# RWKV mixing phase: the inversion of the read denominator goes from GpSimd to the vector engine, and its constant column leaves the weight pack

A Trainium2 kernel in raw Bass, reviewed for correctness before it was run.

## The reference

~~~python
import numpy as np
import jax
import jax.numpy as jnp
def _softmax(x, axis=-1):
    return jax.nn.softmax(x, axis=axis)
def _gelu(x):
    return jax.nn.gelu(x, approximate=True)
def _silu(x):
    return jax.nn.silu(x)
def _sigmoid(x):
    return jax.nn.sigmoid(x)
def _layernorm(x, axis=-1, eps=1e-05):
    m = jnp.mean(x, axis=axis, keepdims=True)
    v = jnp.var(x, axis=axis, keepdims=True)
    return (x - m) / jnp.sqrt(v + eps)
def _scatter_add(tgt, idx, src, axis=0):
    return tgt.at[idx].add(src)
def _segment_sum(src, seg, n):
    return jax.ops.segment_sum(src, seg, n)
kernel_name = 'mk_hybrid_d1_jaxref_r8_cfc63d'
def setup_inputs(seed: int=0):
    np.random.seed(seed)
    _w = jnp.asarray
    def _L0_attn_a_setup():
        import jax, jax.numpy as jnp
        import numpy as np
        B, T, C = (2, 256, 128)
        NH = 16
        HS = C // NH
        BD = max(HS // 4, 16)
        HORIZON = 64
        key = jax.random.key(seed)
        ks = jax.random.split(key, 10)
        s = 0.02
        return {'x': jax.random.normal(ks[0], (B, T, C), dtype=jnp.float32), 'W_disp': jax.random.normal(ks[1], (NH * BD, C), dtype=jnp.float32) * s, 'W_val': jax.random.normal(ks[2], (C, C), dtype=jnp.float32) * s, 'rel_pos_emb': jax.random.normal(ks[3], (HORIZON, BD), dtype=jnp.float32) * s, 'strain_fused_w': jax.random.normal(ks[4], (2 * BD, BD), dtype=jnp.float32) * s, 'strain_fused_b': jnp.zeros((2 * BD,), dtype=jnp.float32), 'pos_proj_w': jax.random.normal(ks[5], (BD, BD), dtype=jnp.float32) * s, 'bond_out_w': jax.random.normal(ks[6], (1, BD), dtype=jnp.float32) * s, 'damage_out_w': jax.random.normal(ks[7], (1, BD), dtype=jnp.float32) * s, 'damage_out_b': jnp.full((1,), -3.0, dtype=jnp.float32), 'c_proj_w': jax.random.normal(ks[8], (C, C), dtype=jnp.float32) * s}
    _L0_attn_a_in = _L0_attn_a_setup()
    def _L0_attn_b_setup():
        import jax, jax.numpy as jnp
        import numpy as np
        import math
        HIDDEN = 128
        NUM_LAYERS = 12
        LAYER_ID = 6
        BATCH = 8
        SEQ = 256
        NEG_INF = -1e+38
        def _wkv_full(k, v, w, u):
            B, T, H = k.shape
            kt = jnp.swapaxes(k, 0, 1)
            vt = jnp.swapaxes(v, 0, 1)
            def step(carry, kv):
                aa, bb, pp = carry
                k_t, v_t = kv
                ww = u + k_t
                p = jnp.maximum(pp, ww)
                e1 = jnp.exp(pp - p)
                e2 = jnp.exp(ww - p)
                wkv_t = (e1 * aa + e2 * v_t) / (e1 * bb + e2 + 1e-09)
                ww2 = w + pp
                p2 = jnp.maximum(ww2, k_t)
                e1b = jnp.exp(ww2 - p2)
                e2b = jnp.exp(k_t - p2)
                return ((e1b * aa + e2b * v_t, e1b * bb + e2b, p2), wkv_t)
            init = (jnp.zeros((B, H), k.dtype), jnp.zeros((B, H), k.dtype), jnp.full((B, H), NEG_INF, k.dtype))
            _, wkvs = jax.lax.scan(step, init, (kt, vt))
            return jnp.swapaxes(wkvs, 0, 1)
        key = jax.random.key(seed)
        ks = jax.random.split(key, 5)
        x = jax.random.normal(ks[0], (BATCH, SEQ, HIDDEN), dtype=jnp.float32)
        ratio_0_to_1 = LAYER_ID / max(NUM_LAYERS - 1, 1)
        h = np.arange(HIDDEN, dtype=np.float64)
        decay = -5.0 + 8.0 * (h / (HIDDEN - 1)) ** (0.7 + 1.3 * ratio_0_to_1)
        time_decay = jnp.asarray(decay, dtype=jnp.float32)
        time_first = jnp.full((HIDDEN,), math.log(0.3), dtype=jnp.float32)
        time_mix_k = jnp.full((1, 1, HIDDEN), 0.65, dtype=jnp.float32)
        time_mix_v = jnp.full((1, 1, HIDDEN), 0.45, dtype=jnp.float32)
        time_mix_r = jnp.full((1, 1, HIDDEN), 0.0, dtype=jnp.float32)
        scale = 0.02
        W_k = jax.random.normal(ks[1], (HIDDEN, HIDDEN), dtype=jnp.float32) * scale
        W_v = jax.random.normal(ks[2], (HIDDEN, HIDDEN), dtype=jnp.float32) * scale
        W_r = jax.random.normal(ks[3], (HIDDEN, HIDDEN), dtype=jnp.float32) * scale
        W_o = jax.random.normal(ks[4], (HIDDEN, HIDDEN), dtype=jnp.float32) * scale
        return {'x': x, 'time_decay': time_decay, 'time_first': time_first, 'time_mix_k': time_mix_k, 'time_mix_v': time_mix_v, 'time_mix_r': time_mix_r, 'W_k': W_k, 'W_v': W_v, 'W_r': W_r, 'W_o': W_o}
    _L0_attn_b_in = _L0_attn_b_setup()
    def _L0_ffn_setup():
        import jax, jax.numpy as jnp
        import numpy as np
        from jax import lax
        T, B, I, M, O = (32, 64, 128, 128, 128)
        def _xavier(key, shape):
            fan_out, fan_in = shape
            limit = float(np.sqrt(6.0 / (fan_in + fan_out)))
            return jax.random.uniform(key, shape, jnp.float32, -limit, limit)
        key = jax.random.key(seed)
        ks = jax.random.split(key, 9)
        x = jax.random.normal(ks[0], (T, B, I), jnp.float32)
        return {'x': x, 'wf': _xavier(ks[1], (M, I)), 'uf': _xavier(ks[2], (M, M)), 'bf': jnp.zeros((M,), jnp.float32), 'wi': _xavier(ks[3], (M, I)), 'ui': _xavier(ks[4], (M, M)), 'bi': jnp.zeros((M,), jnp.float32), 'wc': _xavier(ks[5], (M, I)), 'uc': _xavier(ks[6], (M, M)), 'bc': jnp.zeros((M,), jnp.float32), 'wo': _xavier(ks[7], (O, I)), 'uo': _xavier(ks[8], (O, M)), 'bo': jnp.zeros((O,), jnp.float32), 'in_c': jnp.zeros((M,), jnp.float32)}
    _L0_ffn_in = _L0_ffn_setup()
    _d = {'L0_attn_a_x': _L0_attn_a_in['x'], 'L0_attn_a_W_disp': _L0_attn_a_in['W_disp'], 'L0_attn_a_W_val': _L0_attn_a_in['W_val'], 'L0_attn_a_rel_pos_emb': _L0_attn_a_in['rel_pos_emb'], 'L0_attn_a_strain_fused_w': _L0_attn_a_in['strain_fused_w'], 'L0_attn_a_strain_fused_b': _L0_attn_a_in['strain_fused_b'], 'L0_attn_a_pos_proj_w': _L0_attn_a_in['pos_proj_w'], 'L0_attn_a_bond_out_w': _L0_attn_a_in['bond_out_w'], 'L0_attn_a_damage_out_w': _L0_attn_a_in['damage_out_w'], 'L0_attn_a_damage_out_b': _L0_attn_a_in['damage_out_b'], 'L0_attn_a_c_proj_w': _L0_attn_a_in['c_proj_w'], 'L0_attn_b_time_decay': _L0_attn_b_in['time_decay'], 'L0_attn_b_time_first': _L0_attn_b_in['time_first'], 'L0_attn_b_time_mix_k': _L0_attn_b_in['time_mix_k'], 'L0_attn_b_time_mix_v': _L0_attn_b_in['time_mix_v'], 'L0_attn_b_time_mix_r': _L0_attn_b_in['time_mix_r'], 'L0_attn_b_W_k': _L0_attn_b_in['W_k'], 'L0_attn_b_W_v': _L0_attn_b_in['W_v'], 'L0_attn_b_W_r': _L0_attn_b_in['W_r'], 'L0_attn_b_W_o': _L0_attn_b_in['W_o'], 'L0_ffn_wf': _L0_ffn_in['wf'], 'L0_ffn_uf': _L0_ffn_in['uf'], 'L0_ffn_bf': _L0_ffn_in['bf'], 'L0_ffn_wi': _L0_ffn_in['wi'], 'L0_ffn_ui': _L0_ffn_in['ui'], 'L0_ffn_bi': _L0_ffn_in['bi'], 'L0_ffn_wc': _L0_ffn_in['wc'], 'L0_ffn_uc': _L0_ffn_in['uc'], 'L0_ffn_bc': _L0_ffn_in['bc'], 'L0_ffn_wo': _L0_ffn_in['wo'], 'L0_ffn_uo': _L0_ffn_in['uo'], 'L0_ffn_bo': _L0_ffn_in['bo'], 'L0_ffn_in_c': _L0_ffn_in['in_c']}
    _x0 = _d['L0_attn_a_x']
    _d['L0_attn_a_x'] = jax.random.normal(jax.random.fold_in(jax.random.key(seed), 1), (8, 512, 128), dtype=_x0.dtype)
    del _x0
    return _d
def reference(L0_attn_a_x, L0_attn_a_W_disp, L0_attn_a_W_val, L0_attn_a_rel_pos_emb, L0_attn_a_strain_fused_w, L0_attn_a_strain_fused_b, L0_attn_a_pos_proj_w, L0_attn_a_bond_out_w, L0_attn_a_damage_out_w, L0_attn_a_damage_out_b, L0_attn_a_c_proj_w, L0_attn_b_time_decay, L0_attn_b_time_first, L0_attn_b_time_mix_k, L0_attn_b_time_mix_v, L0_attn_b_time_mix_r, L0_attn_b_W_k, L0_attn_b_W_v, L0_attn_b_W_r, L0_attn_b_W_o, L0_ffn_wf, L0_ffn_uf, L0_ffn_bf, L0_ffn_wi, L0_ffn_ui, L0_ffn_bi, L0_ffn_wc, L0_ffn_uc, L0_ffn_bc, L0_ffn_wo, L0_ffn_uo, L0_ffn_bo, L0_ffn_in_c):
    def _L0_attn_a_ref(x, W_disp, W_val, rel_pos_emb, strain_fused_w, strain_fused_b, pos_proj_w, bond_out_w, damage_out_w, damage_out_b, c_proj_w):
        import jax, jax.numpy as jnp
        import numpy as np
        B, T, C = (2, 256, 128)
        NH = 16
        HS = C // NH
        BD = max(HS // 4, 16)
        HORIZON = 64
        Bx, Tx, Cx = x.shape
        delta = min(HORIZON, Tx)
        gelu = lambda t: jax.nn.gelu(t, approximate=False)
        disp = (x @ W_disp.T).reshape(Bx, Tx, NH, BD).transpose(0, 2, 1, 3)
        val = (x @ W_val.T).reshape(Bx, Tx, NH, HS).transpose(0, 2, 1, 3)
        pad = ((0, 0), (0, 0), (delta - 1, 0), (0, 0))
        idx = jnp.arange(Tx)[:, None] + jnp.arange(delta)[None, :]
        disp_win = jnp.pad(disp, pad)[:, :, idx, :]
        strain = disp_win - disp[:, :, :, None, :]
        fused = strain @ strain_fused_w.T + strain_fused_b
        bond_feats, damage_feats = (fused[..., :BD], fused[..., BD:])
        pos_feat = rel_pos_emb[:delta] @ pos_proj_w.T
        bond_logits = (gelu(bond_feats + pos_feat) @ bond_out_w.T)[..., 0]
        damage = jax.nn.sigmoid((gelu(damage_feats) @ damage_out_w.T)[..., 0] + damage_out_b)
        logits = bond_logits - damage * 10.0
        cmask = jnp.arange(Tx)[:, None] - delta + 1 + jnp.arange(delta)[None, :] >= 0
        logits = jnp.where(cmask, logits, -jnp.inf)
        weights = jax.nn.softmax(logits, axis=-1)
        val_win = jnp.pad(val, pad)[:, :, idx, :]
        out = jnp.einsum('bhtw,bhtwd->bhtd', weights, val_win)
        out = out.transpose(0, 2, 1, 3).reshape(Bx, Tx, Cx)
        return out @ c_proj_w.T
    def _L0_attn_b_ref(x, time_decay, time_first, time_mix_k, time_mix_v, time_mix_r, W_k, W_v, W_r, W_o):
        import jax, jax.numpy as jnp
        import numpy as np
        import math
        HIDDEN = 128
        NUM_LAYERS = 12
        LAYER_ID = 6
        BATCH = 8
        SEQ = 256
        NEG_INF = -1e+38
        def _wkv_full(k, v, w, u):
            B, T, H = k.shape
            kt = jnp.swapaxes(k, 0, 1)
            vt = jnp.swapaxes(v, 0, 1)
            def step(carry, kv):
                aa, bb, pp = carry
                k_t, v_t = kv
                ww = u + k_t
                p = jnp.maximum(pp, ww)
                e1 = jnp.exp(pp - p)
                e2 = jnp.exp(ww - p)
                wkv_t = (e1 * aa + e2 * v_t) / (e1 * bb + e2 + 1e-09)
                ww2 = w + pp
                p2 = jnp.maximum(ww2, k_t)
                e1b = jnp.exp(ww2 - p2)
                e2b = jnp.exp(k_t - p2)
                return ((e1b * aa + e2b * v_t, e1b * bb + e2b, p2), wkv_t)
            init = (jnp.zeros((B, H), k.dtype), jnp.zeros((B, H), k.dtype), jnp.full((B, H), NEG_INF, k.dtype))
            _, wkvs = jax.lax.scan(step, init, (kt, vt))
            return jnp.swapaxes(wkvs, 0, 1)
        x_prev = jnp.pad(x[:, :-1, :], ((0, 0), (1, 0), (0, 0)))
        xk = x * time_mix_k + x_prev * (1.0 - time_mix_k)
        xv = x * time_mix_v + x_prev * (1.0 - time_mix_v)
        xr = x * time_mix_r + x_prev * (1.0 - time_mix_r)
        k = jnp.einsum('bth,oh->bto', xk, W_k)
        v = jnp.einsum('bth,oh->bto', xv, W_v)
        r = jax.nn.sigmoid(jnp.einsum('bth,oh->bto', xr, W_r))
        wkv = _wkv_full(k, v, time_decay, time_first)
        out = jnp.einsum('bth,oh->bto', r * wkv, W_o)
        return out
    def _L0_ffn_ref(x, wf, uf, bf, wi, ui, bi, wc, uc, bc, wo, uo, bo, in_c):
        import jax, jax.numpy as jnp
        import numpy as np
        from jax import lax
        T, B, I, M, O = (32, 64, 128, 128, 128)
        def _xavier(key, shape):
            fan_out, fan_in = shape
            limit = float(np.sqrt(6.0 / (fan_in + fan_out)))
            return jax.random.uniform(key, shape, jnp.float32, -limit, limit)
        batch = x.shape[1]
        c0 = jnp.broadcast_to(in_c, (batch, in_c.shape[0]))
        def step(c, xt):
            ft = jax.nn.sigmoid(xt @ wf.T + c @ uf.T + bf)
            it = jax.nn.sigmoid(xt @ wi.T + c @ ui.T + bi)
            gt = jnp.tanh(xt @ wc.T + c @ uc.T + bc)
            c = ft * c + it * gt
            return (c, None)
        c_final, _ = lax.scan(step, c0, x)
        h = jnp.tanh(jnp.einsum('tbi,oi->tbo', x, wo) + c_final @ uo.T + bo)
        return h
    x = L0_attn_a_x
    x = x + _L0_attn_a_ref(_layernorm(x, axis=-1), L0_attn_a_W_disp, L0_attn_a_W_val, L0_attn_a_rel_pos_emb, L0_attn_a_strain_fused_w, L0_attn_a_strain_fused_b, L0_attn_a_pos_proj_w, L0_attn_a_bond_out_w, L0_attn_a_damage_out_w, L0_attn_a_damage_out_b, L0_attn_a_c_proj_w)
    x = x + _L0_ffn_ref(_layernorm(x, axis=-1), L0_ffn_wf, L0_ffn_uf, L0_ffn_bf, L0_ffn_wi, L0_ffn_ui, L0_ffn_bi, L0_ffn_wc, L0_ffn_uc, L0_ffn_bc, L0_ffn_wo, L0_ffn_uo, L0_ffn_bo, L0_ffn_in_c)
    x = x + _L0_attn_b_ref(_layernorm(x, axis=-1), L0_attn_b_time_decay, L0_attn_b_time_first, L0_attn_b_time_mix_k, L0_attn_b_time_mix_v, L0_attn_b_time_mix_r, L0_attn_b_W_k, L0_attn_b_W_v, L0_attn_b_W_r, L0_attn_b_W_o)
    x = x + _L0_ffn_ref(_layernorm(x, axis=-1), L0_ffn_wf, L0_ffn_uf, L0_ffn_bf, L0_ffn_wi, L0_ffn_ui, L0_ffn_bi, L0_ffn_wc, L0_ffn_uc, L0_ffn_bc, L0_ffn_wo, L0_ffn_uo, L0_ffn_bo, L0_ffn_in_c)
    return x
_drawn_inputs = setup_inputs
def setup_inputs(seed=0):
    import zlib
    import numpy as np
    out = dict(_drawn_inputs(seed))
    spreads = {'L0_attn_a_strain_fused_b': (0.0, 0.8),
     'L0_attn_b_time_first': (-1.2039728164672852, 0.6),
     'L0_attn_b_time_mix_k': (0.6499999761581421, 0.6),
     'L0_attn_b_time_mix_v': (0.44999998807907104, 0.6),
     'L0_attn_b_time_mix_r': (0.0, 0.8),
     'L0_ffn_bf': (0.0, 0.498),
     'L0_ffn_bi': (0.0, 0.47),
     'L0_ffn_bc': (0.0, 0.1),
     'L0_ffn_bo': (0.0, 0.1),
     'L0_ffn_in_c': (0.0, 0.794)}
    factors = {'L0_attn_a_W_disp': 8.0,
     'L0_attn_a_W_val': 6.78,
     'L0_attn_a_rel_pos_emb': 8.0,
     'L0_attn_a_strain_fused_w': 8.0,
     'L0_attn_a_pos_proj_w': 24.048,
     'L0_attn_a_bond_out_w': 8.0,
     'L0_attn_a_damage_out_w': 8.0,
     'L0_attn_a_c_proj_w': 6.824,
     'L0_attn_b_time_decay': 6.869,
     'L0_attn_b_W_k': 8.0,
     'L0_attn_b_W_v': 5.242,
     'L0_attn_b_W_r': 8.0,
     'L0_attn_b_W_o': 5.173}
    for name, (base, spread) in spreads.items():
        noise = np.random.default_rng([zlib.crc32(name.encode()), seed]).standard_normal(out[name].shape)
        drawn = base * np.exp(spread * noise) if base else spread * noise
        out[name] = jnp.asarray(drawn.astype(out[name].dtype))
    for name, factor in factors.items():
        out[name] = (out[name] * factor).astype(out[name].dtype)
    return out
~~~

## The kernel before

This version passed the check below.

Parts that the change does not touch are left out, as marked.

~~~python
from contextlib import ExitStack
import concourse.bass as bass
from concourse import mybir
F32 = mybir.dt.float32
BF16 = mybir.dt.bfloat16
ALU = mybir.AluOpType
ACT = mybir.ActivationFunctionType
AX_X = mybir.AxisListType.X
C = 128
B, T = 8, 512
NH, HS, BD = 16, 8, 16
W = 64
HU, BU = 4, 4
NF = 2 * BD
HG, BG = NH // HU, B // BU
UNITS = HG * BG
LQ = 4
NQ = W // LQ
SLOTS = W
TC = T // W
ND = 4
PAD = W
TP = T + PAD
MASKED = -1.0e38
NEG_INF = -1.0e38
EPS = 1.0e-5
TANH, COMBINE, MAXIMUM, SHIFT = 12, 15, 19, 23
EXPONENT = 28
TOTAL, NORMALISE = 31, 32
TURN, TURN_OUT = 35, 38
WEIGH, WEIGH_OUT = (52, 53, 56, 57), (55, 56, 59, 60)
PROJECT, ADD = (54, 55, 58, 59), (57, 58, 61, 62)
VALUES, VALUES_OUT = 2, 6
NEXT_G = 48
NEXT_ORDER = (3, 2, 1, 0)
def share_differences():
    shares, vector, gpsimd = [], 0.0, 0.0
    for s in range(SLOTS):
        vector += 1.8 * (COMBINE <= s < SHIFT + 4 or TOTAL <= s < TOTAL + 4)
        vector += (s % LQ == 3) + (TURN_OUT <= s < TURN_OUT + 16) + (s in WEIGH_OUT) + (s in ADD)
        gpsimd += 3.6 * (s in range(NORMALISE, NORMALISE + 8, 2))
        n = 2 if vector + (BU - 1) > gpsimd + 3.0 else 1
        vector, gpsimd = vector + BU - n, gpsimd + 2.05 * n
        shares.append(n)
    return shares
POOL_BATCHES = share_differences()
NWIN = BU * TC
_COLS = [
    ("ident", 128), ("mean_w", 1), ("centre_w", 128), ("ones_w", 128), ("minus_half", 4), ("minus_one", 1), ("headmask", 128), ("fusedT", 128), ("disp", HG * 128),
    ("posT", 128), ("relT", W), ("place", LQ * 32), ("valT", 128),
    ("wf", 128), ("uf", 128), ("wi", 128), ("ui", 128), ("wc", 128), ("uc", 128), ("wo", 128), ("uo", 128),
    ("rk", 128), ("rv", 128), ("rr", 128), ("ro", 128),
    ("strain_b", 1), ("out_w", 1), ("damage_b", 1),
    ("bf", 1), ("bi", 1), ("bc", 1), ("bo", 1), ("c0", 1),
    ("td", 1), ("tf", 1), ("mk", 1), ("mv", 1), ("mr", 1),
    ("mask_place", 128), ("mask_rows", PAD + T),
]
COL, WIDTH = {}, 0
for _name, _n in _COLS:
    COL[_name] = (WIDTH, WIDTH + _n)
    WIDTH += _n
def program(nc, xT_dram, pack_dram, cp_dram, out_dram):
    logit_dram = nc.dram_tensor("logit_scratch", (UNITS, BU * 2 * HU, TC, W, W), F32, kind="Internal").ap()
    value_dram = nc.dram_tensor("value_scratch", (UNITS, C, NWIN, HU * HS), F32, kind="Internal").ap()
    with ExitStack() as ctx:
        def sb(name, shape, dt=F32):
            return ctx.enter_context(nc.sbuf_tensor(name, shape, dt))
        def sem(name):
            return ctx.enter_context(nc.semaphore(name))
        x = sb("residual", [128, B, T])
        xn = sb("xn", [128, B, TP])
        pack = sb("weights", [128, WIDTH])
        table = sb("table", [128, BU, TP])
        diff = sb("diff", [128, ND, BU, T])
        gelu = sb("gelu", [128, 2, BU, T])
        band = sb("band", [128, 3 * W - 1, W])
        side = sb("side", [128, 2 * W * W])
        value = sb("value", [128, NWIN, HU * HS])
        stage = sb("stage", [128, 2, T])
        attn = sb("attn", [128, 2, T])
        comb = sb("comb", [128, HG, 128])
        comb_u = sb("comb_u", [128, 128])
        cproj_u = sb("cproj_u", [128, 128])
        blockW = sb("blockW", [HU * BD, 128])
        posb = sb("posb", [128, W])
        outw = sb("outw", [128, LQ, 32])
        half_db = sb("half_db", [128, 1])
        mask_sel = sb("mask_sel", [LQ, 128], BF16)
        mask_rows = sb("mask_rows", [LQ, PAD + T], BF16)
        stat = sb("stat", [128, 3, W])
        psum = ctx.enter_context(nc.psum_tensor("psum", [128, 8, 512], F32))
        self_ps = psum[:, 0:BU, :]
        logit_ps = psum[:, 4:6, :]
        turn_ps = psum[:, 6:8, :]
        damage = side[:, 0:W * W].rearrange("p (w i) -> p w i", w=W)
        bandT = side[:, :].rearrange("p (i r) -> p i r", r=128)
        wpart = band[:, W:2 * W, :]
        def col(name, rows=128):
            a, b = COL[name]
            return pack[0:rows, a:b]
        s_load = sem("inputs_loaded")
        s_setup_v = sem("setup_by_vector")
        s_setup_p = sem("setup_by_gpsimd")
        s_setup_t = sem("setup_by_tensor")
        areas = {
            "band": [band[:, :, :].rearrange("p a b -> p (a b)"), 0],
            "side": [side[:, :], 0],
            "diff": [diff[:, :, :, :].rearrange("p a b t -> p (a b t)"), 0],
            "gelu": [gelu[:, :, :, :].rearrange("p a b t -> p (a b t)"), 0],
            "table": [table[:, :, :].rearrange("p b t -> p (b t)"), 0],
        }
        def scratch(width, area):
            flat, at = areas[area]
            areas[area][1] = at + width
            return flat[:, at:at + width]
        norm_buffers = {
            "square": [scratch(T, "gelu") for _ in range(4)], "spread": [scratch(T, "gelu") for _ in range(4)],
            "diagonal": [scratch(T, "diff") for _ in range(4)], "small": [scratch(8, "diff") for _ in range(4)],
        }
        with nc.Block() as block:
            @block.sync
            def _(sp):
# ... lines 123 to 132 left out
            def _(dve):
                dve.wait_ge(s_load, 32)
                dve.tensor_tensor(blockW[:, :], col("fusedT", HU * BD), col("headmask", HU * BD),
                                  ALU.mult).then_inc(s_setup_v, 1)
                dve.tensor_scalar(outw[:, :, :].rearrange("p l m -> p (l m)"), col("place"), col("out_w"), None,
# ... lines 138 to 147 left out
            def _(pe):
                pe.wait_ge(s_load, 32)
                pe.wait_ge(s_setup_v, 1)
                a = COL["disp"][0]
                for g in range(HG):
                    pe.matmul(psum[:, 4, g * 128:(g + 1) * 128], pack[0:HU * BD, a + g * 128:a + (g + 1) * 128],
                              blockW[:, :], start=True, stop=True)
# ... lines 155 to 163 left out
class Norm:
# ... lines 165 to 177 left out
    def centre(self, pe, b):
        pe.matmul(self.x_bank(b), self.m["col"]("centre_w"), self.m["x"][:, b, :],
                  start=True, stop=True).then_inc(self.centred, 1)
    def square(self, act, b):
        act.wait_ge(self.centred, b + 1)
        act.activation(self.set("square", b), self.x_bank(b), ACT.Square).then_inc(self.squared, 1)
    def sums(self, pe, b):
        pe.wait_ge(self.squared, b + 1)
        for k in range(T // 128):
            mm = pe.matmul(self.y_bank(b)[:, k:k + 1], self.set("square", b)[:, k * 128:(k + 1) * 128],
                           self.m["col"]("mean_w")[:, 0:1], start=True, stop=True)
        mm.then_inc(self.summed, 1)
    def guard(self, dve, b):
# ... lines 191 to 193 left out
    def root(self, pool, b):
        pool.wait_ge(self.guarded, b + 1)
        pool.tensor_tensor(self.set("small", b)[:, 4:8], self.set("small", b)[:, 0:4],
                           self.m["col"]("minus_half"), ALU.pow).then_inc(self.rooted, 1)
    def diag(self, dve, b):
        dve.wait_ge(self.rooted, b + 1)
        dve.tensor_tensor(self.set("diagonal", b).rearrange("p (k m) -> p k m", m=128),
                          self.m["col"]("ident").unsqueeze(1).broadcast_to([128, 4, 128]),
                          self.set("small", b)[:, 4:8].unsqueeze(2).broadcast_to([128, 4, 128]),
                          ALU.mult).then_inc(self.diagonal, 1)
    def spread_out(self, pe, b):
        pe.wait_ge(self.diagonal, b + 1)
        pe.matmul(self.y_bank(b), self.m["col"]("ones_w"), self.set("diagonal", b),
                  start=True, stop=True).then_inc(self.spread, 1)
    def fetch(self, act, b):
# ... lines 209 to 249 left out
def attention(nc, sem, m):
# ... lines 251 to 289 left out
    with nc.Block() as block:
        @block.tensor
        def _(pe):
            def unit(u, produce, consume, first=False):
                def turn(g):
# ... lines 295 to 297 left out
                    for k in range(4):
                        i = 4 * g + k
                        mm = pe.transpose(turn_ps[:, g % 2, k * 128:(k + 1) * 128],
                                          band[:, W - 1 - i:3 * W - 1 - i, i], col("ident"))
                    mm.then_inc(turned, 1)
                def weigh(b):
# ... lines 304 to 326 left out
                def own_columns(v, b):
                    pe.matmul(self_ps[:, b, :], comb_u[:, :],
                              xn[:, bass.ds((v // HG) % BG * BU + b, 1), PAD:].rearrange("p a t -> p (a t)"),
                              start=True, stop=True).then_inc(self_ready, 1)
                if first:
# ... lines 332 to 393 left out
        def _(dve):
            def unit(u, produce, consume, first=False):
# ... lines 396 to 400 left out
                def softmax(s):
# ... lines 402 to 414 left out
                    if step == SHIFT:
                        dve.wait_ge(maxed, 4 * (u - 1) + c + 1)
                        dve.tensor_tensor(v, v, mx.unsqueeze(1).broadcast_to([128, W, ci]),
                                          ALU.subtract).then_inc(shifted, 1)
                    if step == TOTAL:
# ... lines 420 to 430 left out
                def add(b):
                    dve.wait_ge(projected, 4 * (u - 1) + b + 1)
                    xb = x[:, bass.ds(((u - 1) // HG) * BU + b, 1), :].rearrange("p a t -> p (a t)")
                    dve.tensor_tensor(xb, xb, turn_ps[:, b % 2, :], ALU.add).then_inc(added, 1)
                def values_out_(g):
                    dve.wait_ge(values_done, g + 1)
                    if g >= 2:
                        dve.wait_ge(values_stored[g % 2], 16 * HG * (g // 2))
                    dve.tensor_copy(vstage[:, g % 2, :], turn_ps[:, g % 2, :]).then_inc(values_out, 1)
                if produce:
# ... lines 441 to 449 left out
                for s in range(SLOTS):
# ... lines 451 to 464 left out
                    if produce and s == NEXT_G - ND:
                        dve.tensor_copy(comb_u[:, :], comb[:, bass.ds((u + 1) % HG, 1), :].rearrange(
                            "p a m -> p (a m)")).then_inc(comb_ready, 1)
                    if consume:
# ... lines 469 to 481 left out
        def _(pool):
            def unit(u, produce, consume, first=False):
                for s in range(SLOTS):
# ... lines 485 to 493 left out
                    if consume and NORMALISE <= s < NORMALISE + 8 and (s - NORMALISE) % 2 == 0:
                        c = (s - NORMALISE) // 2
                        v = chunk(wpart, c)
                        pool.wait_ge(recip_done, 4 * (u - 1) + c + 1)
                        pool.tensor_tensor(v, v, stat[:, 2, c * ci:(c + 1) * ci].unsqueeze(1).broadcast_to(
                            [128, W, ci]), ALU.mult).then_inc(probs, 1)
            unit(0, True, False, first=True)
# ... lines 501 to 504 left out
        def _(sp):
            def unit(u, produce, consume, first=False):
# ... lines 507 to 523 left out
                def weights():
                    sp.dma_start(cproj_u[:, :], cp_dram[bass.ds((u - 1) % HG, 1), :, :].rearrange(
                        "a p m -> (a p) m")).then_inc(unit_weights, 16)
                    sp.dma_start(value[:, :, :], value_dram[bass.ds(u - 1, 1), :, :, :].rearrange(
                        "a p n d -> (a p) n d")).then_inc(unit_weights, 16)
                def store_values(g):
                    sp.wait_ge(values_out, g + 1)
                    bg, n0 = (4 * g) // NWIN, (4 * g) % NWIN
                    for hg in range(HG):
                        src = vstage[:, g % 2, :].rearrange("p (k n) -> p k n", k=4)[:, :, hg * 32:(hg + 1) * 32]
                        sp.dma_start(value_dram[bg * HG + hg, :, n0:n0 + 4, :], src).then_inc(
                            values_stored[g % 2], 16)
                for q in range(NQ):
# ... lines 537 to 547 left out
                if first:
                    for k in range(2):
                        sp.wait_ge(values_stored[k], 16 * HG * 8)
            unit(0, True, False, first=True)
            with sp.Fori(1, UNITS) as u:
# ... lines 553 to 556 left out
class FeedForwardBuffers:
# ... lines 558 to 569 left out
    def prepare(self, dve, col):
# ... lines 571 to 576 left out
        for s in (self.state[0], self.state2[0]):
            dve.tensor_scalar(s, col("c0").broadcast_to([128, T]), 2.0, None, ALU.mult).then_inc(self.ready, 1)
        dve.wait_ge(self.ready, self.READY)
def norm_and_gates(m, ff, tag, state, out_dram=None):
# ... lines 581 to 588 left out
    HALF = T // 2
    AHEAD = 2
# ... lines 591 to 656 left out
                            act.wait_ge(stepped, 2 * (b - 1) + k + 1)
                        act.activation(ff.gates[g][:, h], zbank[k][g], ACT.Tanh, bias=ff.bias[:, g:g + 1],
                                       scale=0.5 if g < 2 else 1.0).then_inc(gated, 1)
                    if b + AHEAD < B:
                        if k == 0:
                            norm.square(act, b + AHEAD)
                        else:
                            norm.fetch(act, b + AHEAD)
            if out_dram is not None:
                for b in range(B):
                    act.wait_ge(out_z, b + 1)
                    if b >= 2:
                        act.wait_ge(out_added, b - 1)
                    act.activation(ff.out[b % 2], psum[:, 4 + b % 4, :], ACT.Tanh,
                                   bias=col("bo")).then_inc(out_tanh, 1)
        @block.gpsimd
        def _(pool):
            for b in range(B):
                norm.root(pool, b)
        @block.vector
        def _(dve):
            if out_dram is None:
                ff.prepare(dve, col)
            for b in range(AHEAD):
                norm.guard(dve, b)
            for b in range(AHEAD):
                norm.diag(dve, b)
            for b in range(AHEAD):
                norm.scale(dve, b)
            for b in range(B):
                for k in range(2):
                    h = slice(k * HALF, (k + 1) * HALF)
                    dve.wait_ge(gated, 6 * b + 3 * k + 1)
                    dve.scalar_tensor_tensor(ff.prod[0][:, h], ff.gates[0][:, h], 1.0, state[b % 2][:, h],
                                             ALU.add, ALU.mult).then_inc(prods, 1)
                    dve.wait_ge(gated, 6 * b + 3 * k + 3)
                    dve.scalar_tensor_tensor(ff.prod[1][:, h], ff.gates[1][:, h], 1.0, ff.gates[2][:, h],
                                             ALU.add, ALU.mult).then_inc(prods, 1)
                    dve.wait_ge(prods, 4 * b + 2 * k + 2)
                    dve.scalar_tensor_tensor(state[(b + 1) % 2][:, h], ff.prod[0][:, h], 0.5,
                                             ff.prod[1][:, h], ALU.mult, ALU.add).then_inc(stepped, 1)
                    if b + AHEAD < B:
                        if k == 0:
                            norm.guard(dve, b + AHEAD)
                        else:
                            norm.diag(dve, b + AHEAD)
                            norm.scale(dve, b + AHEAD)
            if out_dram is None:
                dve.wait_ge(stepped, 2 * B)
            else:
                for b in range(B):
                    dve.wait_ge(out_tanh, b + 1)
                    dve.tensor_tensor(x[:, b, :], x[:, b, :], ff.out[b % 2], ALU.add).then_inc(out_added, 1)
        if out_dram is not None:
            @block.sync
            def _(sp):
                for b in range(B):
                    sp.wait_ge(out_added, b + 1)
                    sp.dma_start(out_dram[:, b, :], x[:, b, :]).then_inc(stored, 16)
                sp.wait_ge(stored, 16 * B)
def output_norm_and_mix(m, ff):
    nc, sem, psum, x, xn, col, scratch = (m[k] for k in ("nc", "sem", "psum", "x", "xn", "col", "scratch"))
    def two(area, width=T):
        return [scratch(width, area) for _ in range(2)]
    delta, v_sb, gate = two("side"), two("side"), two("side")
    mixed = [scratch(T, "side") for _ in range(3)]
    pp, aa, bb = two("side", T + 1), two("side", T + 1), two("side", T + 1)
    d1, d2 = scratch(T, "band"), scratch(T, "band")
    e1b, e2b, e1, e2 = two("band"), two("band"), two("band"), two("band")
    ev, part = scratch(T, "diff"), two("diff")
    den, num = two("diff"), two("diff")
    h_ps, x3, stats, k_ps, v_ps, r_ps, o_ps = (psum[:, k, :] for k in range(7))
    norm = Norm(m, "norm3", lambda b: x3, lambda b: stats, 2)
    minus_one = col("minus_one").broadcast_to([128, T])
    init = sem("mix_buffers_initialised")
    hz, h_done, h_added = sem("h_z"), sem("h_tanh"), sem("h_added")
    delta_done = sem("mix_delta")
    mixed_done = sem("mix_mixed")
    k_done, v_done, r_done = sem("mix_k"), sem("mix_v"), sem("mix_r")
    v_copied, gate_done = sem("mix_v_copied"), sem("mix_gate_tanh")
    maximum = sem("mix_running_maximum")
    d1_done, d2_done = sem("mix_d1"), sem("mix_d2")
    args_b, args_r = sem("mix_carry_arguments"), sem("mix_read_arguments")
    exp_b, exp_r = sem("mix_carry_weights"), sem("mix_read_weights")
    ev_done, aa_done, bb_done = sem("mix_ev"), sem("mix_aa"), sem("mix_bb")
    part0_done, part1_done = sem("mix_e2_v"), sem("mix_e1_aa")
    num_done = sem("mix_numerator")
    den_done = sem("mix_denominator")
    inverted = sem("mix_denominator_inverted")
    ratio, gated = sem("mix_ratio"), sem("mix_gated")
    out_done, out_added = sem("mix_out"), sem("mix_out_added")
    def turns():
        for j in range(B + 4):
            yield tuple(j - age if 0 <= j - age < B else None for age in range(5))
    with nc.Block() as block:
        @block.tensor
        def _(pe):
            for b0, b1, b2, b3, b4 in turns():
                if b0 is not None:
                    b = b0
                    if b:
                        pe.wait_ge(h_done, b)
                    pe.matmul(h_ps, col("wo"), xn[:, b, PAD:], start=True, stop=False)
                    pe.matmul(h_ps, ff.rec[3], ff.state[B % 2], start=False, stop=True).then_inc(hz, 1)
                    pe.wait_ge(h_added, b + 1)
                    if b:
                        pe.wait_ge(norm.scaled, b)
                    norm.centre(pe, b)
                    norm.sums(pe, b)
                if b1 is not None:
                    b = b1
                    pe.wait_ge(mixed_done, 3 * b + 1)
                    if b:
                        pe.wait_ge(d2_done, b)
                    pe.matmul(k_ps, col("rk"), mixed[0], start=True, stop=True).then_inc(k_done, 1)
                    pe.wait_ge(mixed_done, 3 * b + 2)
                    if b:
                        pe.wait_ge(v_copied, b)
                    pe.matmul(v_ps, col("rv"), mixed[1], start=True, stop=True).then_inc(v_done, 1)
                if b0 is not None:
                    norm.spread_out(pe, b0)
                if b1 is not None:
                    b = b1
                    pe.wait_ge(mixed_done, 3 * b + 3)
                    if b:
                        pe.wait_ge(gate_done, b)
                    pe.matmul(r_ps, col("rr"), mixed[2], start=True, stop=True).then_inc(r_done, 1)
                if b3 is not None:
                    b = b3
                    pe.wait_ge(gated, b + 1)
                    if b:
                        pe.wait_ge(out_added, b)
                    pe.matmul(o_ps, ff.ro, gate[b % 2], start=True, stop=True).then_inc(out_done, 1)
        @block.scalar
        def _(act):
            for b0, b1, b2, b3, b4 in turns():
                if b2 is not None:
                    b, k = b2, b2 % 2
                    act.wait_ge(d2_done, b + 1)
                    if b >= 2:
                        act.wait_ge(part1_done, b - 1)
                        act.wait_ge(den_done, 2 * (b - 1))
                    act.activation(e1[k], d2, ACT.Relu).then_inc(args_r, 1)
                    act.activation(e2[k], d2, ACT.Relu, scale=-1.0).then_inc(args_r, 1)
                if b0 is not None:
                    b = b0
                    act.wait_ge(hz, b + 1)
                    if b >= 2:
                        act.wait_ge(h_added, b - 1)
                    act.activation(ff.out[b % 2], h_ps, ACT.Tanh, bias=col("bo")).then_inc(h_done, 1)
                if b2 is not None:
                    b, k = b2, b2 % 2
                    for n, t in enumerate((e1, e2)):
                        act.wait_ge(args_r, 2 * b + n + 1)
                        act.activation(t[k], t[k], ACT.Exp, scale=-1.0).then_inc(exp_r, 1)
                    act.wait_ge(r_done, b + 1)
                    if b >= 2:
                        act.wait_ge(out_done, b - 1)
                    act.activation(gate[k], r_ps, ACT.Tanh, scale=0.5).then_inc(gate_done, 1)
                if b0 is not None:
                    norm.square(act, b0)
                if b1 is not None:
                    b, k = b1, b1 % 2
                    act.wait_ge(v_done, b + 1)
                    if b >= 2:
                        act.wait_ge(part0_done, b - 1)
                    act.copy(v_sb[k], v_ps).then_inc(v_copied, 1)
                if b0 is not None:
                    norm.fetch(act, b0)
                if b1 is not None:
                    b, k = b1, b1 % 2
                    act.wait_ge(d1_done, b + 1)
                    if b >= 2:
                        act.wait_ge(aa_done, b - 1)
                    act.activation(e1b[k], d1, ACT.Relu, scale=-1.0).then_inc(args_b, 1)
                    act.activation(e2b[k], d1, ACT.Relu).then_inc(args_b, 1)
                    for n, t in enumerate((e1b, e2b)):
                        act.wait_ge(args_b, 2 * b + n + 1)
                        act.activation(t[k], t[k], ACT.Exp, scale=-1.0).then_inc(exp_b, 1)
        @block.gpsimd
        def _(pool):
            for k in range(2):
                pool.memset(pp[k][:, 0:1], NEG_INF).then_inc(init, 1)
                pool.memset(aa[k][:, 0:1], 0.0).then_inc(init, 1)
                pool.memset(bb[k][:, 0:1], 0.0).then_inc(init, 1)
            pool.wait_ge(init, 6)
            for b0, b1, b2, b3, b4 in turns():
                if b2 is not None:
                    b, k = b2, b2 % 2
                    pool.wait_ge(exp_b, 2 * b + 2)
                    pool.wait_ge(v_copied, b + 1)
                    if b:
                        pool.wait_ge(aa_done, b)
                    pool.tensor_tensor(ev, e2b[k], v_sb[k], ALU.mult).then_inc(ev_done, 1)
                if b0 is not None:
                    b = b0
                    pool.wait_ge(h_done, b + 1)
                    pool.tensor_tensor(x[:, b, :], x[:, b, :], ff.out[b % 2], ALU.add).then_inc(h_added, 1)
                if b2 is not None:
                    b, k = b2, b2 % 2
                    pool.wait_ge(exp_r, 2 * b + 2)
                    if b:
                        pool.wait_ge(num_done, b)
                    pool.tensor_tensor(part[0], e2[k], v_sb[k], ALU.mult).then_inc(part0_done, 1)
                    pool.wait_ge(aa_done, b + 1)
                    pool.tensor_tensor(part[1], e1[k], aa[k][:, 0:T], ALU.mult).then_inc(part1_done, 1)
                if b0 is not None:
                    norm.root(pool, b0)
                if b2 is not None:
                    b, k = b2, b2 % 2
                    pool.wait_ge(den_done, 2 * b + 2)
                    pool.tensor_tensor(den[k], den[k], minus_one, ALU.pow).then_inc(inverted, 1)
                    pool.wait_ge(part0_done, b + 1)
                    pool.wait_ge(part1_done, b + 1)
                    if b >= 2:
                        pool.wait_ge(gated, b - 1)
                    pool.tensor_tensor(num[k], part[0], part[1], ALU.add).then_inc(num_done, 1)
                if b0 is not None:
                    b = b0
                    pool.wait_ge(norm.scaled, b + 1)
                    if b >= 2:
                        pool.wait_ge(mixed_done, 3 * (b - 1))
                    pool.tensor_tensor(delta[b % 2], xn[:, b, PAD:], xn[:, b, PAD - 1:TP - 1],
                                       ALU.subtract).then_inc(delta_done, 1)
        @block.vector
        def _(dve):
            dve.wait_ge(init, 6)
            for b0, b1, b2, b3, b4 in turns():
                if b3 is not None:
                    b, k = b3, b3 % 2
                    dve.wait_ge(num_done, b + 1)
                    dve.wait_ge(inverted, b + 1)
                    dve.tensor_tensor(num[k], num[k], den[k], ALU.mult).then_inc(ratio, 1)
                if b1 is not None:
                    b = b1
                    dve.wait_ge(delta_done, b + 1)
                    for n, (name, read) in enumerate((("mk", k_done), ("mv", v_done), ("mr", r_done))):
                        if b:
                            dve.wait_ge(read, b)
                        dve.scalar_tensor_tensor(mixed[n], delta[b % 2], col(name), xn[:, b, PAD - 1:TP - 1],
                                                 ALU.mult, ALU.add).then_inc(mixed_done, 1)
                if b2 is not None:
                    b, k = b2, b2 % 2
                    dve.wait_ge(exp_b, 2 * b + 2)
                    dve.tensor_tensor_scan(bb[k][:, 1:T + 1], e1b[k], e2b[k], 0.0, ALU.mult,
                                           ALU.add).then_inc(bb_done, 1)
                    dve.wait_ge(ev_done, b + 1)
                    if b >= 2:
                        dve.wait_ge(part1_done, b - 1)
                    dve.tensor_tensor_scan(aa[k][:, 1:T + 1], e1b[k], ev, 0.0, ALU.mult,
                                           ALU.add).then_inc(aa_done, 1)
                    dve.wait_ge(exp_r, 2 * b + 2)
                    dve.wait_ge(bb_done, b + 1)
                    dve.tensor_tensor(den[k], e1[k], bb[k][:, 0:T], ALU.mult).then_inc(den_done, 1)
                    dve.wait_ge(den_done, 2 * b + 1)
                    dve.scalar_tensor_tensor(den[k], e2[k], 1.0e-9, den[k], ALU.add, ALU.add).then_inc(den_done, 1)
                if b0 is not None:
                    norm.guard(dve, b0)
                if b3 is not None:
                    b, k = b3, b3 % 2
                    dve.wait_ge(ratio, b + 1)
                    dve.wait_ge(gate_done, b + 1)
                    dve.scalar_tensor_tensor(gate[k], gate[k], 1.0, num[k], ALU.add, ALU.mult).then_inc(gated, 1)
                if b4 is not None:
                    b = b4
                    dve.wait_ge(out_done, b + 1)
                    dve.tensor_tensor(x[:, b, :], x[:, b, :], o_ps, ALU.add).then_inc(out_added, 1)
                if b0 is not None:
                    norm.diag(dve, b0)
                if b1 is not None:
                    b, k = b1, b1 % 2
                    old, new = pp[k][:, 0:T], pp[k][:, 1:T + 1]
                    dve.wait_ge(k_done, b + 1)
                    dve.tensor_tensor_scan(new, col("td").broadcast_to([128, T]), k_ps, NEG_INF, ALU.add,
                                           ALU.max).then_inc(maximum, 1)
                    dve.wait_ge(maximum, b + 1)
                    if b:
                        dve.wait_ge(args_b, 2 * b)
                    dve.scalar_tensor_tensor(d1, old, col("td"), k_ps, ALU.add, ALU.subtract).then_inc(d1_done, 1)
                if b0 is not None:
                    norm.scale(dve, b0)
                if b1 is not None:
                    b, k = b1, b1 % 2
                    if b:
                        dve.wait_ge(args_r, 2 * b)
                    dve.scalar_tensor_tensor(d2, k_ps, col("tf"), pp[k][:, 0:T], ALU.add,
                                             ALU.subtract).then_inc(d2_done, 1)
            dve.wait_ge(out_added, B)
def kernel(**inputs):
    import numpy as np
    import concourse.bacc as bacc
    from concourse.bass_utils import run_bass_kernel_spmd as run
    A = {k: np.asarray(v) for k, v in inputs.items()}
    a = {k[len("L0_attn_a_"):]: v for k, v in A.items() if k.startswith("L0_attn_a_")}
    r = {k[len("L0_attn_b_"):]: v for k, v in A.items() if k.startswith("L0_attn_b_")}
    f = {k[len("L0_ffn_"):]: v for k, v in A.items() if k.startswith("L0_ffn_")}
    headmask = np.kron(np.eye(HU, dtype=np.float32), np.ones((BD, NF), np.float32))
    place = np.zeros((HU, 2, BD, LQ, 2, HU, LQ), np.float32)
    for h in range(HU):
        for kind in range(2):
            for lag in range(LQ):
                place[h, kind, :, lag, kind, h, LQ - 1 - lag] = 1.0
    mask_place = np.zeros((LQ, BU, 2, HU, LQ), np.float32)
    mask_rows = np.zeros((LQ, PAD + T), np.float32)
    for w in range(LQ):
        mask_place[w, :, 0, :, w] = 1.0
        mask_rows[w, :PAD + LQ - 1 - w] = MASKED
    def columns(v, n=1):
        return np.tile(np.asarray(v).reshape(-1, 1), (n, 1))
    parts = {
        "ident": np.eye(128, dtype=np.float32),
        "mean_w": np.full((128, 1), 1.0 / C, np.float32),
        "centre_w": np.eye(128, dtype=np.float32) - np.float32(1.0 / C),
        "ones_w": np.ones((128, 128), np.float32),
        "minus_half": np.full((128, 4), -0.5, np.float32),
        "minus_one": np.full((128, 1), -1.0, np.float32),
        "headmask": headmask,
        "fusedT": np.tile(a["strain_fused_w"].T, (HU, HU)),
        "disp": a["W_disp"].reshape(HG, HU * BD, C).transpose(1, 0, 2).reshape(HU * BD, HG * C),
        "posT": np.tile(np.concatenate([a["pos_proj_w"].T, np.zeros((BD, BD), np.float32)], 1), (1, HU)),
        "relT": a["rel_pos_emb"][::-1].T,
        "place": place.reshape(128, LQ * 32),
        "valT": a["W_val"].T,
        "wf": f["wf"].T, "uf": f["uf"].T, "wi": f["wi"].T, "ui": f["ui"].T,
        "wc": f["wc"].T, "uc": f["uc"].T, "wo": f["wo"].T, "uo": f["uo"].T,
        "rk": r["W_k"].T, "rv": r["W_v"].T, "rr": r["W_r"].T, "ro": r["W_o"].T,
        "strain_b": columns(a["strain_fused_b"], HU),
        "out_w": columns(np.concatenate([a["bond_out_w"][0], a["damage_out_w"][0]]), HU),
        "damage_b": columns(a["damage_out_b"], 128),
        "bf": columns(f["bf"]), "bi": columns(f["bi"]), "bc": columns(f["bc"]), "bo": columns(f["bo"]),
        "c0": columns(f["in_c"]),
        "td": columns(r["time_decay"]), "tf": columns(r["time_first"]),
        "mk": columns(r["time_mix_k"]), "mv": columns(r["time_mix_v"]), "mr": columns(r["time_mix_r"]),
        "mask_place": mask_place.reshape(LQ, 128), "mask_rows": mask_rows,
    }
    pack = np.zeros((128, WIDTH), np.float32)
    for name, part in parts.items():
        lo, hi = COL[name]
        pack[:part.shape[0], lo:hi] = part
    cp = np.zeros((HG, HU, 32, C), np.float32)
    cp[:, :, :HS, :] = a["c_proj_w"].T.reshape(HG, HU, HS, C)
    xT = np.ascontiguousarray(a["x"].transpose(2, 0, 1))
    nc = bacc.Bacc("TRN2", target_bir_lowering=False, num_devices=1)
    arrays = {"xT": xT, "pack": pack, "cp": cp.reshape(HG, 128, C)}
    args = [nc.dram_tensor(k, v.shape, mybir.dt.from_np(v.dtype), kind="ExternalInput").ap()
            for k, v in arrays.items()]
    args.append(nc.dram_tensor("outT", (128, B, T), F32, kind="ExternalOutput").ap())
    program(nc, *args)
    res = run(nc, [arrays], core_ids=[0])
    return np.ascontiguousarray(res.results[0]["outT"].transpose(1, 2, 0))
~~~

## The change

The time-mix phase divides a numerator by a denominator for each batch. GpSimd used to invert the denominator with `ALU.pow` against a broadcast column of minus ones. The vector engine now does it with one `dve.reciprocal`, placed after the next norm's guard so that it fills time there. GpSimd loses a full-width pass and a wait on the vector engine, and the `minus_one` column leaves `_COLS` and `parts`.

~~~diff
--- before.py
+++ after.py
@@ -45,9 +45,9 @@
     return shares
 POOL_BATCHES = share_differences()
 NWIN = BU * TC
 _COLS = [
-    ("ident", 128), ("mean_w", 1), ("centre_w", 128), ("ones_w", 128), ("minus_half", 4), ("minus_one", 1), ("headmask", 128), ("fusedT", 128), ("disp", HG * 128),
+    ("ident", 128), ("mean_w", 1), ("centre_w", 128), ("ones_w", 128), ("minus_half", 4), ("headmask", 128), ("fusedT", 128), ("disp", HG * 128),
     ("posT", 128), ("relT", W), ("place", LQ * 32), ("valT", 128),
     ("wf", 128), ("uf", 128), ("wi", 128), ("ui", 128), ("wc", 128), ("uc", 128), ("wo", 128), ("uo", 128),
     ("rk", 128), ("rv", 128), ("rr", 128), ("ro", 128),
     ("strain_b", 1), ("out_w", 1), ("damage_b", 1),
@@ -726,9 +726,8 @@
     ev, part = scratch(T, "diff"), two("diff")
     den, num = two("diff"), two("diff")
     h_ps, x3, stats, k_ps, v_ps, r_ps, o_ps = (psum[:, k, :] for k in range(7))
     norm = Norm(m, "norm3", lambda b: x3, lambda b: stats, 2)
-    minus_one = col("minus_one").broadcast_to([128, T])
     init = sem("mix_buffers_initialised")
     hz, h_done, h_added = sem("h_z"), sem("h_tanh"), sem("h_added")
     delta_done = sem("mix_delta")
     mixed_done = sem("mix_mixed")
@@ -863,10 +862,8 @@
                 if b0 is not None:
                     norm.root(pool, b0)
                 if b2 is not None:
                     b, k = b2, b2 % 2
-                    pool.wait_ge(den_done, 2 * b + 2)
-                    pool.tensor_tensor(den[k], den[k], minus_one, ALU.pow).then_inc(inverted, 1)
                     pool.wait_ge(part0_done, b + 1)
                     pool.wait_ge(part1_done, b + 1)
                     if b >= 2:
                         pool.wait_ge(gated, b - 1)
@@ -911,8 +908,12 @@
                     dve.wait_ge(den_done, 2 * b + 1)
                     dve.scalar_tensor_tensor(den[k], e2[k], 1.0e-9, den[k], ALU.add, ALU.add).then_inc(den_done, 1)
                 if b0 is not None:
                     norm.guard(dve, b0)
+                if b2 is not None:
+                    b, k = b2, b2 % 2
+                    dve.wait_ge(den_done, 2 * b + 2)
+                    dve.reciprocal(den[k], den[k]).then_inc(inverted, 1)
                 if b3 is not None:
                     b, k = b3, b3 % 2
                     dve.wait_ge(ratio, b + 1)
                     dve.wait_ge(gate_done, b + 1)
@@ -968,9 +969,8 @@
         "mean_w": np.full((128, 1), 1.0 / C, np.float32),
         "centre_w": np.eye(128, dtype=np.float32) - np.float32(1.0 / C),
         "ones_w": np.ones((128, 128), np.float32),
         "minus_half": np.full((128, 4), -0.5, np.float32),
-        "minus_one": np.full((128, 1), -1.0, np.float32),
         "headmask": headmask,
         "fusedT": np.tile(a["strain_fused_w"].T, (HU, HU)),
         "disp": a["W_disp"].reshape(HG, HU * BD, C).transpose(1, 0, 2).reshape(HU * BD, HG * C),
         "posT": np.tile(np.concatenate([a["pos_proj_w"].T, np.zeros((BD, BD), np.float32)], 1), (1, HU)),
~~~

## The check

The check is the build for the chip, then a run in the instruction-level simulator with its race detector on. The run must end, and the outputs must be finite and agree with the reference within bounds. The ways it can end:

A. it passes
B. a data race: two accesses to the same memory (SBUF, PSUM or DRAM) that nothing orders, a PSUM bank conflict among them
C. a semaphore race: a wait that different increments can meet, or an increment or clear that is not ordered with a wait and can change what the wait sees
D. deadlock or hang: instructions wait on each other for ever, whether the build finds the cycle, the simulator stops, or the run times out
E. NaN or inf turns up in an output or on the way
F. wrong values: finite, but they differ from the reference by more than the check allows
G. a read of memory that was never written or still holds another tile's data, or an access out of bounds
H. the build refuses the kernel: no space, an operand or instruction that the hardware rules do not allow, or a check of the builder such as low-precision accumulation
I. the chip stops the program with an error

## The review, before the run

**`den[k]`, the buffer that changes hands.** Every writer and reader is now on the vector engine.
- In the turn with b2 = b, the first product raises `den_done` to 2b+1. The in-place add waits for that and raises it to 2b+2.
- The new line waits with `dve.wait_ge(den_done, 2 * b + 2)` before `dve.reciprocal(den[k], den[k])`. The same-engine read after write is therefore held by a semaphore.
- In the next turn, b3 = b waits with `dve.wait_ge(inverted, b + 1)` before `num * den`.
- `den[k]` is next written for b+2, one turn after that ratio. The gate step in between waits with `dve.wait_ge(ratio, b + 1)`, so the reuse is ordered.

**`inverted`.** It has one incrementer, and it rises once per b2, eight times in all. Batch b is inverted in turn b+2 and waited for at the start of turn b+3, when exactly b+1 increments have been issued. The increment precedes its wait in the same instruction stream, so no cycle can form. For b = 7 these are turns 9 and 10, inside the 12 turns of `turns()`.

**What GpSimd loses with its `den_done` wait.** Each later GpSimd write needs its own order.
- `num[k]` waits for `gated, b - 1`. That covers the last vector read, at batch b-2 with the same parity.
- `part[0]` and `part[1]` follow the wait for `num_done, b`.
- `ev` waits for `aa_done, b`, which covers the scan that read the previous `ev`.
- `delta` waits for `mixed_done, 3 * (b - 1)`, and the `xn` it reads is covered by `norm.scaled`.
- `part[1]` reads `aa[k]` after `aa_done, b + 1`.

None of these leaned on the removed wait. In turns 8 and 9 there is no b0, so `norm.scaled` no longer paces GpSimd. At b = 7, `ev` still needs `aa_done` 7 and `num[1]` still needs `gated` 6.

**Other engines.**
- ScalarE reuses `e1` and `e2` behind `part1_done, b - 1` and `den_done, 2 * (b - 1)`. The count is still two increments per batch, and the reciprocal does not touch `den_done`.
- `bb[k]` is overwritten two turns after the product that read it, and `den_done` was waited for in between.
- The `d2_done` wait at the start of ScalarE's next turn carries the vector scans into the reuse of `e1b` and `e2b`. That path never went through GpSimd's `den_done` wait.
- No PSUM bank is involved: `den` is in the `diff` area, and the matmul waits are untouched.

**Loop variables.** The inserted block sets `b, k = b2, b2 % 2`, and the b3 block after it sets its own pair. No stale index leaks.

**Weight pack.** `WIDTH` drops from 3859 to 3858, and every column after `minus_half` moves down by one. Host packing and kernel slicing both use `COL`, so they move together. fp32 needs only 4-byte starts, and `centre_w` already sat at odd column 129, so new odd offsets are no new kind of operand. SBUF use is about 204 KiB per partition, slightly smaller than before.

**Numerics.** One of `e1` and `e2` is exp(0) = 1. After the first step `bb` is at least 1, because each carry step also has one weight equal to 1. At t = 0 the old maximum is -1e38, so `e1` is 0 and `e2` is 1. The denominator therefore stays near or above 1, and the reciprocal makes no inf. The Trainium skill's VectorE page describes the reciprocal as a hardware iterative divide, and the ScalarE page recommends VectorE for it, so precision is not a concern.

**Build.** `dve.reciprocal(out, in)` is an ordinary fp32 SBUF-to-SBUF vector instruction, and in-place use reads and writes the same elements in order.

**Least trusted place.** The removed column name: a use of `col("minus_one")` in an omitted part would fail at build. The only alias visible was the local `minus_one` in `output_norm_and_mix`, and its definition and sole use are both gone. The softmax also publishes its inverses through `recip_done` before GpSimd only multiplies, so it does not appear to need the constant.

Chances: A 0.94, B 0.015, C 0.01, D 0.005, E 0.005, F 0.01, G 0.003, H 0.01, I 0.002.

Forecast: A

## The result

The version passed the check.

## Which parts matter

Each of these was run through the same check:

- the change without its part at lines 49 to 49 (from `("ident", 128), ("mean_w", 1), ("centre_w", 128), ("ones_w", 128), ("m`) of the kernel before: passed the check
- the change without its part at lines 915 to 915 (from `if b3 is not None:`) of the kernel before: deadlocked ("DeadlockException: Deadlock detected! / simulate(): machine quiescent with 8 timeline(s) still parked — deadlock: /   core 0 I-5051: parked on SemWait { wait: SyncWait { sync_type: semaphore, id: 175, ant_name: Some("mix_mixed"), wait_mode: sem_ge_imm, wait_value: Some(7), wait_reg: None }, receive_overhead_ns: 12 }")

## Why

The riskiest place is `inverted`. The diff removes its old incrementer, the `ALU.pow` line on GpSimd, and adds a new one on the vector engine. The wait at the top of the b3 block stays.

**What the left-out run shows.** Without the inserted block, `inverted` has no incrementer. The tool reports a deadlock with 8 timelines parked and prints one of them, on `mix_mixed` with `wait_value: Some(7)`. The only printed waits on `mixed_done` are 3b+1, 3b+2 and 3b+3 on TensorE and `3 * (b - 1)` on GpSimd. Seven is 3·2+1, so the waiter is TensorE at b1 = 2, in turn 3.

In code order, the vector engine enters turn 3 with the b3 block for b = 0, which waits with `dve.wait_ge(inverted, b + 1)`, that is for 1. Its b1 block, which makes `mixed` for batch 2, comes after that. Turns 1 and 2 gave `mixed_done` three increments each, so it stands at 6. TensorE waits for the seventh increment, the vector engine stands before it, and nothing raises `inverted`. The message does not print the vector engine's own wait. That link is counted from the code.

**Why the full change holds.** `dve.reciprocal(den[k], den[k]).then_inc(inverted, 1)` runs in turn b+2, and the wait for it is in turn b+3 of the same stream. For b = 7 these are turns 9 and 10 of 12. Each increment is issued before its wait, so the wait cannot block its own producer.

**The data in `den[k]`.** The product waits for `exp_r` and `bb_done`. The in-place add waits for `dve.wait_ge(den_done, 2 * b + 1)`, the reciprocal for `2 * b + 2`, and the ratio for `inverted`. Every step on the shared buffer has a semaphore between writer and reader. The Trainium skill's page "VectorE: DVE Perf Modes" says that program order alone does not make a same-engine read after write safe on trn2 between consecutive vector instructions, so the waits guard these steps although only one engine is involved. Dropping the new `den_done` wait is the small slip there (not run).

**The removed GpSimd wait.** GpSimd's later work never depended on it. `num[k]` is held by `gated, b - 1`, `part` by `num_done, b`, and `ev` by `aa_done, b`. The passing run, with the race detector on, agrees.

**The weight pack.** The run that keeps `("minus_one", 1)` in `_COLS` passed, and so did the full version. In the first, the column stays zero and no printed line reads it. In the second, every later column moves down by one, and host and kernel both take positions from `COL`. So the column's removal is not what the pass depends on. Dropping the column while keeping `col("minus_one")` would raise a missing key (not run).

**The numbers.** At each position one of `e1`, `e2` is exp(0) = 1. After the first step `bb` is at least 1, so the denominator stays at or above 1, or near 1 at t = 0 where `e2` carries it. The reciprocal cannot overflow.

The evidence does not settle whether the change saves time, nor how the error of the reciprocal compares with that of the old power.

## On a chip

A simulator pass does not show that the chip's reciprocal rounds as the simulated one does; nothing shown measures that. Consecutive vector instructions have a measured same-engine read-after-write hazard on trn2, and the code guards `den[k]` against it with the `den_done` and `inverted` waits.

## The review in hindsight

The forecast was right. The step that decided it was the count on `inverted`: "It has one incrementer, and it rises once per b2, eight times in all", followed by placing the increment in turn b+2 and the wait in turn b+3. The run without the inserted block bears this out, since with no incrementer the program stops, and the count of 7 on `mix_mixed` puts the stop at turn 3.

The list of what GpSimd lost with its `den_done` wait was the other necessary step, because removing a wait can also remove an order that other buffers relied on. It went through `num`, `part`, `ev` and `delta` one by one.

It named the removed column as the least trusted place. The two passing runs, with and without the column, show that the column did not matter. It had already seen that the only printed alias and its sole use were both gone.

One inference was too quick. From "hardware iterative divide" and the ScalarE page's advice it concluded that "precision is not a concern". Neither gives an error bound. The argument that the denominator stays near or above 1 rules out inf, and agreement within bounds was shown only by the run.

## What to carry to other kernels

When an operation moves to another engine, find the one increment that its consumers wait for and check that it moved too: here, with the old incrementer gone and no new one, the program deadlocked. The parked wait that the tool prints may be on a different semaphore, so count its value back to a trip and look for the engine that should have raised it. Keep semaphore waits between dependent steps even when they all end up on the vector engine, since the Trainium skill's VectorE page says program order alone does not protect such a read. Then list each buffer that the old engine's removed wait might have ordered, and find another wait for it.
